# A change to a kernel

A Trainium2 kernel in Tile for eight cores. Each change is traced through the code before it is run; then its result is given, and at the end why.

## The inputs

From the reference program:

~~~python
kernel_name = 'mk_perceiver_d1_seqx_r2_02f293'
~~~

The reference program's inputs, by name, type and shape, before any split over the cores:

~~~text
x: bfloat16 [16, 64, 512]
ctx_768: bfloat16 [16, 512, 384]
L0_xattn_Wq: bfloat16 [512, 512]
L0_xattn_Wk: bfloat16 [384, 512]
L0_xattn_Wv: bfloat16 [384, 512]
L0_xattn_Wo: bfloat16 [512, 512]
L0_xattn_bo: bfloat16 [512]
L0_attn_Wq: bfloat16 [512, 512]
L0_attn_Wk: bfloat16 [512, 512]
L0_attn_Wv: bfloat16 [512, 512]
L0_attn_Wf: bfloat16 [16, 512]
L0_attn_Wg1: bfloat16 [32, 512]
L0_attn_Wg2: bfloat16 [512, 32]
L0_attn_ln_w: bfloat16 [512]
L0_attn_Wo: bfloat16 [512, 512]
L0_ffn_gate_w: bfloat16 [512, 8]
L0_ffn_w1: bfloat16 [8, 512, 2048]
L0_ffn_b1: bfloat16 [8, 2048]
L0_ffn_w2: bfloat16 [8, 2048, 512]
L0_ffn_b2: bfloat16 [8, 512]
~~~

## The kernel

This version passes the check below. Parts that the changes do not touch are left out, as marked.

~~~python
import numpy as np
import ml_dtypes
from concourse import bass, libnrt, mybir
from concourse import replica_groups as RG
from concourse.expressions import smin
BF = mybir.dt.bfloat16
F32 = mybir.dt.float32
I32 = mybir.dt.int32
U32 = mybir.dt.uint32
F16 = mybir.dt.float16
AF = mybir.ActivationFunctionType
OP = mybir.AluOpType
AX = mybir.AxisListType
ET = mybir.EngineType
CORES = ("core_a", "core_b", "hbm")
C0 = 320
PIECES = ((0, 2), (2, 4))
OB = 448
YW = OB + 1152
def input_shard_spec():
    return {
        "x": (CORES, None, None),
        "ctx_768": (CORES, None, None),
        "L0_ffn_w1": (CORES, None, None),
        "L0_ffn_w2": (CORES, None, None),
        "L0_ffn_b1": (CORES, None),
        "L0_attn_Wq": (CORES, None),
        "L0_attn_Wk": (CORES, None),
        "L0_attn_Wv": (CORES, None),
        "L0_attn_Wo": (CORES, None),
    }
def _consts():
    idx = np.arange(128)
    ustrict = (idx[:, None] < idx[None, :]).astype(np.float32)
    e64 = np.zeros((128, 64), np.float32)
    e64[idx, idx % 64] = 1.0
    e0 = e64.copy()
    e0[:, 0] = 0.0
    packed = np.concatenate([ustrict, np.ones((128, 128), np.float32), e64, e0], axis=1)
    return packed.astype(ml_dtypes.bfloat16)
def kernel(tc, ins, outs):
    nc = tc.nc
    V, S, G, PE, SY = nc.vector, nc.scalar, nc.gpsimd, nc.tensor, nc.sync
    out = outs[0].rearrange("b s d -> (b s) d")
    from contextlib import ExitStack
    ctx = ExitStack()
# ... lines 47 to 52 stand in the diff
        cst_d = nc.inline_tensor(pk, name="cst")
        iota_d = nc.inline_tensor(np.tile(np.arange(1, 1025, dtype=np.float16), (128, 1)), name="iotac")
        io8_d = nc.inline_tensor(np.tile(np.arange(8, dtype=np.uint32), (128, 1)), name="iota8")
        cst = cp.tile([128, pk.shape[1]], BF, name="cst")
        idt = cp.tile([128, 128], BF, name="idt")
        id_d = nc.inline_tensor(np.eye(128, dtype=np.float32).astype(ml_dtypes.bfloat16), name="identc")
        ident = idt[:, :]
        ustr = cst[:, 0:128]
        ones = cst[:, 128:256]
        e64 = cst[:, 256:320]
        e0 = cst[:, 320:384]
        iota = cp.tile([128, 1024], F16, name="iota")
        io8 = cp.tile([128, 8], U32, name="io8")
        NG = 1024 + 64
        gwall = ab.tile([128, 8, NG], BF, name="gwall")
        xall = cp.tile([128, 8, 512], BF, name="xall")
        mall = cp.tile([128, 8, 16], BF, name="mall")
        PW = [128 * (p[1] - p[0]) for p in PIECES]
        NP = len(PIECES)
        yall = [cp.tile([128, 8, w], BF, name=f"yall{i}") for i, w in enumerate(PW)]
        fall = [cp.tile([128, 8, w], BF, name=f"fall{i}") for i, w in enumerate(PW)]
        cc = ctx.enter_context(tc.collective(
            replica_groups=[list(range(8))], sems=3 + 2 * NP,
            shared_outs=[gwall[:], xall[:], mall[:]] + [t[:] for t in yall + fall]))
        ctxn = ab.tile([128, 8, 384], BF, name="ctxn")
        wkt = ab.tile([128, 3, 512], BF, name="wkt")
        wvt = ab.tile([128, 3, 512], BF, name="wvt")
        wqt = ab.tile([128, 4, 512], BF, name="wqt")
        wot = ab.tile([128, 4, 512], BF, name="wot")
        bot = ab.tile([1, 512], BF, name="bot")
        xb = cp.tile([128, 512], BF, name="xb")
        gwn = [ab.tile([128, 512], BF, name=f"gwn{i}") for i in range(2)]
        wfg = ab.tile([48, 512], BF, name="wfg")
        wg2 = ab.tile([128, 4, 32], BF, name="wg2")
        lnb = ab.tile([128, 512], BF, name="lnb")
        gatew = cp.tile([128, 4, 8], BF, name="gatew")
        gater = cp.tile([128, 8], BF, name="gater")
        b1n = cp.tile([16, 128], BF, name="b1n")
        b2n = cp.tile([8, 512], BF, name="b2n")
        w1 = cp.tile([128, 4, 2048], BF, name="w1")
        w2 = cp.tile([128, 16, 512], BF, name="w2")
        yT = cp.tile([128, 4, YW], BF, name="yT")
        hi = slice(64, 128)
        cin = ins["ctx_768"]
        SY.dma_start(out=idt[:], in_=id_d[:, :])
        S.dma_start(out=ctxn[:, 0:4, :], in_=cin[0].rearrange("(p n) d -> p n d", n=4))
        SY.dma_start(out=wkt[:], in_=ins["L0_xattn_Wk"].rearrange("(k p) f -> p k f", p=128))
        S.dma_start(out=ctxn[:, 4:8, :], in_=cin[1].rearrange("(p n) d -> p n d", n=4))
        SY.dma_start(out=xb[:], in_=ins["x"].rearrange("b s d -> (b s) d"))
        SY.dma_start(out=wqt[:], in_=ins["L0_xattn_Wq"].rearrange("(k p) f -> p k f", p=128))
        SY.dma_start(out=gwn[1][0:64, :], in_=ins["L0_attn_Wv"][:, :])
        SY.dma_start(out=gwn[1][64:128, :], in_=ins["L0_attn_Wo"][:, :])
        SY.dma_start(out=lnb[hi, :], in_=ins["L0_attn_ln_w"].rearrange("(o f) -> o f", o=1).to_broadcast([64, 512]))
        SY.dma_start(out=wvt[:], in_=ins["L0_xattn_Wv"].rearrange("(k p) f -> p k f", p=128))
        SY.dma_start(out=gwn[0][0:64, :], in_=ins["L0_attn_Wq"][:, :])
        SY.dma_start(out=gwn[0][64:128, :], in_=ins["L0_attn_Wk"][:, :])
        SY.dma_start(out=gatew[:], in_=ins["L0_ffn_gate_w"].rearrange("(k p) e -> p k e", p=128))
        SY.dma_start(out=cst[:], in_=cst_d[:, :])
        pid = nc.sync.partition_id()
        SY.dma_start(out=gater[hi, :], in_=ins["L0_ffn_gate_w"][bass.ds(pid * 64, 64), :])
        SY.dma_start(out=wfg[0:16, :], in_=ins["L0_attn_Wf"][:, :])
        SY.dma_start(out=wfg[16:48, :], in_=ins["L0_attn_Wg1"][:, :])
        SY.dma_start(out=wg2[:], in_=ins["L0_attn_Wg2"].rearrange("(k p) f -> p k f", p=128))
        SY.dma_start(out=wot[:], in_=ins["L0_xattn_Wo"].rearrange("(k p) f -> p k f", p=128))
        SY.dma_start(out=bot[:], in_=ins["L0_xattn_bo"].rearrange("(o f) -> o f", o=1))
        SY.dma_start(out=b1n[:], in_=ins["L0_ffn_b1"][0].rearrange("(k p) -> k p", p=128))
        SY.dma_start(out=b2n[:], in_=ins["L0_ffn_b2"][:, :])
# ... lines 120 to 127 stand in the diff
        def rsqrt(o, var, n=1):
            G.tensor_tensor(out=o, in0=var, in1=nhalf[:, 0:n], op=OP.pow)
        def stats(src, eps, nm):
            st = wk.tile([128, 6], F32, name="st" + nm)
            mv = wk.tile([128, 2], F32, name="mv" + nm)
            ve = wk.tile([128, 1], F32, name="ve" + nm)
            rs = wk.tile([128, 1], F32, name="rs" + nm)
            V.bn_stats(out=st[:], in_=src)
            V.bn_aggr(out=mv[:], in_=st[:])
            V.tensor_scalar(out=ve[:], in0=mv[:, 1:2], scalar1=eps, scalar2=None, op0=OP.add)
            rsqrt(rs[:], ve[:])
            return mv, rs
        def layernorm(src, dst, eps, nm):
            mv, rs = stats(src, eps, nm)
            V.tensor_scalar(out=dst, in0=src, scalar1=mv[:, 0:1], scalar2=rs[:], op0=OP.subtract, op1=OP.mult)
            return rs
        tog = [0]
        def evict(o, i):
            tog[0] ^= 1
            if tog[0]:
                V.tensor_copy(o, i)
            else:
                S.copy(o, i)
        def tp(dst_ps, src, k):
            PE.transpose(dst_ps, src, ident[0:k, 0:k])
        x2 = cp.tile([128, 512], F32, name="x2")
        x3 = cp.tile([128, 512], F32, name="x3")
        wfgT = ab.tile([128, 4, 48], BF, name="wfgT")
        wg2T = ab.tile([32, 512], BF, name="wg2T")
        b1T = cp.tile([128, 16], F32, name="b1T")
        gwmine = ab.tile([128, NG], BF, name="gwmine")
        gwc = cp.tile([128, 4, 8], F32, name="gwc")
        gch = cp.tile([128, 4, 8], BF, name="gch")
# ... lines 161 to 259 stand in the diff
                    b = b0 ^ u
                    p0 = 64 * u
# ... lines 262 to 296 stand in the diff
        px = ptile([128, 512])
# ... lines 298 to 363 stand in the diff
        V.tensor_reduce(out=rk[:], in_=k2[:].rearrange("p (h d) -> p h d", d=32), axis=AX.X, op=OP.add)
# ... lines 365 to 397 stand in the diff
        pb = ptile([128, 16, 32])
        for u in range(2):
            c = slice(8 * u, 8 * u + 8)
            V.tensor_tensor(out=am[:, c, :], in0=an[:, c, :], in1=dT[:, c, :], op=OP.mult)
            V.tensor_tensor(out=vs[:, c, :], in0=vg[:, 256 * u:256 * u + 256].rearrange("p (h d) -> p h d", d=32), in1=rk[:, c].unsqueeze(2).to_broadcast([128, 8, 32]), op=OP.mult)
            for h in range(8 * u, 8 * u + 8):
# ... lines 404 to 456 stand in the diff
        V.tensor_scalar(out=ofi[:, 0:8], in0=pof[0:1, :], scalar1=ofb[:], scalar2=None, op0=OP.add)
        V.tensor_copy(ofi[:, 8:9], ofb[:])
        slr = cp.tile([128, 8], F32, name="slr")
# ... lines 460 to 465 stand in the diff
            return ps.tile(shape, dt, name=name, tag="ph", bufs=4)
        def ytile(shape, name="py"):
            return ps.tile(shape, F32, name=name, tag="py", bufs=3)
        P = fp.tile([128, 8, 128], BF, name="P")
        for r in range(8):
            V.tensor_scalar(out=P[:, r, :], in0=iota[:, 0:128], scalar1=slr[:, r:r + 1], scalar2=None, op0=OP.is_equal)
        why = "counts of a 0/1 mask over 1024 tokens, plus a fixed base"
        cnt = nc.values_load(ofi[0:1, 7:8], min_val=0, max_val=OB + 1024, skip_runtime_bounds_check_because=why)
# ... lines 474 to 480 stand in the diff
            mw = fp.tile([128, 8], BF, name="mw")
            sw = fp.tile([128, 8], F32, name="sw")
            Pw = fp.tile([128, 8, 512], BF, name="Pw")
            xw = fp.tile([128, 4, 512], BF, name="xw")
            hw = fp.tile([128, 16, 512], BF, name="hw")
            pg_ = ytile([128, 8])
            V.tensor_tensor(out=mw[:], in0=mi[:], in1=mr, op=OP.subtract)
            PE.matmul(pg_[:], ustr, mr, start=True, stop=False)
            PE.matmul(pg_[:], ones, mw[:], start=False, stop=True)
            V.scalar_tensor_tensor(out=sw[:], in0=pg_[:], scalar=1.0, in1=mr, op0=OP.add, op1=OP.mult)
            with tc.For_i(0, 1024, 512) as c0:
                for r in range(8):
                    V.tensor_scalar(out=Pw[:, r, :], in0=iota[:, 0:512], scalar1=sw[:, r:r + 1], scalar2=None, op0=OP.is_equal)
                V.tensor_scalar(out=sw[:], in0=sw[:], scalar1=-512.0, scalar2=None, op0=OP.add)
                for d in range(4):
                    px_ = ytile([128, 512])
                    for r in range(8):
                        PE.matmul(px_[:], xall[:, r, 128 * d:128 * d + 128], Pw[:, r, :], start=r == 0, stop=r == 7)
                    V.tensor_copy(xw[:, d, :], px_[:])
                for f in range(16):
                    ph = ytile([128, 512])
                    for d in range(4):
                        PE.matmul(ph[:], w1[:, d, 128 * f:128 * f + 128], xw[:, d, :], start=d == 0, stop=d == 3)
                    S.activation(out=hw[:, f, :], in_=ph[:], func=AF.Gelu, bias=b1T[:, f:f + 1], scale=1.0)
                for d in range(4):
                    py_ = ytile([128, 512])
                    for f in range(16):
                        PE.matmul(py_[:], w2[:, f, 128 * d:128 * d + 128], hw[:, f, :], start=f == 0, stop=f == 15)
                    V.tensor_copy(yT[:, d, bass.ds(c0 + OB, 512)], py_[:])
        xg = fp.tile([128, 4, C0], BF, name="xg")
        hT = fp.tile([128, 16, C0], BF, name="hT")
        ysend = [fp.tile([128, 8, w], BF, name=f"ysend{i}") for i, w in enumerate(PW)]
        pwT = fp.tile([128, 8, 128], BF, name="pwT")
        wT = fp.tile([8, 128], BF, name="wT")
        for d in range(4):
            for r in range(8):
                dst = pgx[d][:, 0:128] if r == 0 else pgx[d][:, bass.ds(win[r], 128)]
                PE.matmul(dst, xall[:, r, 128 * d:128 * d + 128], P[:, r, :], start=False, stop=r == 7)
            evict(xg[:, d, :], pgx[d][:, 0:C0])
        for f in range(16):
            ph = htile([128, C0])
            for d in range(4):
                PE.matmul(ph[:], w1[:, d, 128 * f:128 * f + 128], xg[:, d, :], start=d == 0, stop=d == 3)
            S.activation(out=hT[:, f, :], in_=ph[:], func=AF.Gelu, bias=b1T[:, f:f + 1], scale=1.0)
        dlt = cp.tile([128, 1], F32, name="dlt")
        V.scalar_tensor_tensor(out=dlt[:], in0=m8[:, 0:1], scalar=m8[:, 1:2], in1=rs4[:], op0=OP.subtract, op1=OP.mult)
        S.activation(out=dlt[:], in_=dlt[:], func=AF.Tanh, scale=0.5)
        wa = cp.tile([128, 2], F32, name="wa")
        V.tensor_scalar(out=wa[:, 0:1], in0=dlt[:], scalar1=0.5, scalar2=0.5, op0=OP.mult, op1=OP.add)
        V.tensor_scalar(out=wa[:, 1:2], in0=dlt[:], scalar1=-0.5, scalar2=0.5, op0=OP.mult, op1=OP.add)
        W = cp.tile([128, 8], F32, name="W")
        V.tensor_scalar(out=M12[:, 0], in0=M12[:, 0], scalar1=wa[:, 0:1], scalar2=None, op0=OP.mult)
        V.scalar_tensor_tensor(out=W[:], in0=M12[:, 1], scalar=wa[:, 1:2], in1=M12[:, 0], op0=OP.mult, op1=OP.add)
        Wb = cp.tile([128, 8], BF, name="Wb")
        V.tensor_copy(Wb[:], W[:])
        plc = ps.tile([128, 8], F32, name="plc", tag="sm", bufs=1)
        PE.matmul(plc[:], ustr, msend[:, :, 0], start=True, stop=True)
        sll = cp.tile([128, 8], F32, name="sll")
        V.scalar_tensor_tensor(out=sll[:], in0=plc[:], scalar=1.0, in1=msend[:, :, 0], op0=OP.add, op1=OP.mult)
        pw = fp.tile([128, 8, 128], BF, name="pw")
        for e in range(8):
            V.tensor_scalar(out=pw[:, e, :], in0=iota[:, 0:128], scalar1=sll[:, e:e + 1], scalar2=W[:, e:e + 1], op0=OP.is_equal, op1=OP.mult)
        ptw = ps.tile([128, 8, 128], BF, name="ptw", tag="sm", bufs=1)
        for e in range(8):
            tp(ptw[:, e, :], pw[:, e, :], 128)
        V.tensor_copy(pwT[:], ptw[:])
        ptw2 = ps.tile([8, 128], BF, name="ptw2", tag="sm", bufs=1)
        tp(ptw2[:], Wb[:], 128)
        V.tensor_copy(wT[:], ptw2[:])
        for i in range(NP):
            G.memset(fall[i][:, 1:8, :], 0.0)
        def out_mm(i, fs, pys):
            for f in fs:
                for d in range(*PIECES[i]):
                    PE.matmul(pys[d - PIECES[i][0]][:], w2[:, f, 128 * d:128 * d + 128], hT[:, f, :], start=f == 0, stop=f == 15)
        def send_back(i):
            lo, up = PIECES[i]
            n = up - lo
            q = 8 // n if n in (1, 2, 4) else 2
            for r0 in range(0, 8, q):
                pt = htile([128, q, PW[i]], BF)
                for r in range(r0, r0 + q):
                    for d in range(lo, up):
                        PE.transpose(pt[:, r - r0, 128 * (d - lo):128 * (d - lo) + 128], yT[:, d, bass.ds(offs[r], 128)], ident)
                evict(ysend[i][:, r0:r0 + q, :], pt[:])
            return cc.remote_dma_broadcast_einops(yall[i][:], ysend[i][:], remote_sem=cc.sems[3 + i], rearrange="R p S f -> S p R f")
        def finish(i, inc):
            lo, up = PIECES[i]
            cc.wait_inc(cc.sems[3 + i], inc, acquire=[yall[i][:]])
# ... lines 570 to 573 left out
            V.tensor_tensor(out=fall[i][:, 0, :], in0=pf[:], in1=x3[:, 128 * lo:128 * up], op=OP.add)
        inca = []
        for i in range(NP):
            pys = [ytile([128, C0]) for d in range(*PIECES[i])]
            out_mm(i, range(8), pys)
            if i:
                inca.append(send_back(i - 1))
            out_mm(i, range(8, 16), pys)
            for d in range(*PIECES[i]):
                evict(yT[:, d, 0:C0], pys[d - PIECES[i][0]][:])
        inca.append(send_back(NP - 1))
        for i in range(NP):
            finish(i, inca[i])
        for arm in tc.SwitchCoreId([ET.Pool], n=128):
            rk_ = arm.logical % 8
            base = arm.logical - rk_
            dst = int(RG.logical_to_physical_core_id(base))
            pa_ = libnrt.PhysicalAddress.from_phys(dst)
            if rk_:
                for i in range(NP):
                    cc.remote_dma(fall[i][:, rk_, :], fall[i][:, 0, :], remote_sem=cc.sems[3 + NP + i], pid=pa_.pnc, routing_id=pa_.rid,
                                  dma_engine_mask=RG.get_dma_mask_from_physical(arm.pa.phys, dst))
            else:
                tot = sum(bin(RG.get_dma_mask_from_physical(int(RG.logical_to_physical_core_id(base + r)), dst)).count("1") for r in range(1, 8))
                for i in range(NP):
                    cc.wait_inc(cc.sems[3 + NP + i], tot, acquire=[fall[i][:]])
        for i, (lo, up) in enumerate(PIECES):
            SY.dma_start(out=out[:, 128 * lo:128 * up].rearrange("(r p) f -> p r f", p=128), in_=fall[i][:])
~~~

## The check

Each version is built for the chip and then run in the instruction-level simulator with its race detector on. The run must end, and the outputs must be finite and agree with the reference within bounds. A version can fail by a data race, a semaphore race, a deadlock, NaN or inf, wrong values, a read of memory that it has not written, or a refusal by the build. The simulator fills memory that was never written with NaN and refuses most reads of bytes that still belong to an earlier tile. Tile gives a tile its slot at its first write; tiles of one tag take their slots in the order in which the code first writes them, while other ready work may be reordered; a deadlock over slots is found when the kernel is built.

## Change 1, to the kernel above

~~~diff
--- before.py
+++ after.py
@@ -47,6 +47,7 @@
     with ctx:
         cp = ctx.enter_context(tc.sbuf_pool(name="persist", bufs=1))
         wk = ctx.enter_context(tc.sbuf_pool(name="work", bufs=2))
+        order = ctx.enter_context(ExitStack())
         abctx = ExitStack()
         ab = abctx.enter_context(tc.sbuf_pool(name="ab", bufs=1))
         pk = _consts()
@@ -120,8 +121,9 @@
         SY.dma_start(out=iota[:], in_=iota_d[:, :])
         SY.dma_start(out=io8[:], in_=io8_d[:, :])
         nhalf = cp.tile([128, 16], F32, name="nhalf")
-        zer = cp.tile([128, 512], BF, name="zer")
+        zer = cp.tile([128, 128], BF, name="zer")
         V.memset(zer[:], 0.0)
+        zmov = zer[:, 0:1].to_broadcast([128, 512])
         G.memset(nhalf[:], -0.5)
         G.memset(yT[:, :, C0:C0 + 128], 0.0)
         G.memset(yT[:, :, OB + 1024:YW], 0.0)
@@ -161,99 +163,86 @@
         gcl = cp.tile([128, 4, 8], BF, name="gcl")
         psctx = ExitStack()
         ps = psctx.enter_context(tc.psum_pool(name="psA", bufs=1))
+        order.enter_context(tc.manual_schedule(engines={ET.PE, ET.DVE, ET.Activation, ET.Pool}))
         def ptile(shape, dt=F32, name="mm"):
             return ps.tile(shape, dt, name=name, tag="mm", bufs=6)
-        def ttile(shape, name="pt"):
-            return ps.tile(shape, BF, name=name, tag="pt", bufs=2)
-        def transpose4(src, dst, ev=None):
-            pt = ttile([128, 4, 128])
-            for k in range(4):
-                tp(pt[:, k, :], src[:, 128 * k:128 * k + 128], 128)
-            (ev or V.tensor_copy)(dst, pt[:])
-        wrm = ptile([128, 512])
-        for i in range(8):
-            PE.matmul(wrm[:], zer[:, 0:128], zer[:], start=True, stop=True)
+        def ttile(shape, name="pt", dt=BF):
+            return ps.tile(shape, dt, name=name, tag="pt", bufs=2)
+        def transpose4(src, ncol=4, c0=0):
+            pt = ttile([128, ncol, 128])
+            for k in range(ncol):
+                tp(pt[:, k, :], src[:, c0 + 128 * k:c0 + 128 * k + 128], 128)
+            return pt
+        def warm(n):
+            wrm = ptile([128, 512])
+            for _ in range(n):
+                PE.matmul(wrm[:], zer[:, :], zmov, start=True, stop=True)
         ctxT = ab.tile([128, 3, 1024], BF, name="ctxT")
         kT = ab.tile([128, 4, 2, 512], BF, name="kT")
         vv = ab.tile([128, 8, 512], BF, name="vv")
         xn = ab.tile([128, 512], BF, name="xn")
         xnT = ab.tile([128, 4, 128], BF, name="xnT")
-        def ctx_t(b):
-            for d in range(3):
-                pt = ttile([128, 4, 128])
-                for n in range(4):
-                    tp(pt[:, n, :], ctxn[:, 4 * b + n, 128 * d:128 * d + 128], 128)
-                evict(ctxT[:, d, 512 * b:512 * b + 512], pt[:].rearrange("p a b -> p (a b)"))
-        def kproj(b):
-            for m in range(4):
-                pk_ = ptile([128, 512])
-                for d in range(3):
-                    PE.matmul(pk_[:], wkt[:, d, 128 * m:128 * m + 128], ctxT[:, d, 512 * b:512 * b + 512], start=d == 0, stop=d == 2)
-                evict(kT[:, m, b, :], pk_[:])
-        def vproj(n):
+        DC, AC = V.tensor_copy, S.copy
+        def ctx_t(b, d, ev):
+            pt = ttile([128, 4, 128])
+            for n in range(4):
+                tp(pt[:, n, :], ctxn[:, 4 * b + n, 128 * d:128 * d + 128], 128)
+            ev(ctxT[:, d, 512 * b:512 * b + 512], pt[:].rearrange("p a b -> p (a b)"))
+        def kmm(pk_, m, b, d):
+            PE.matmul(pk_[:], wkt[:, d, 128 * m:128 * m + 128], ctxT[:, d, 512 * b:512 * b + 512], start=d == 0, stop=d == 2)
+        def vproj(n, ev):
             pv = ptile([128, 512])
             for d in range(3):
                 PE.matmul(pv[:], ctxT[:, d, 128 * n:128 * n + 128], wvt[:, d, :], start=d == 0, stop=d == 2)
-            (V.tensor_copy if n in (0, 1) else S.copy)(vv[:, n, :], pv[:])
-        ctx_t(0)
-        kproj(0)
-        ctx_t(1)
-        layernorm(xb[:], xn[:], 1e-5, "1")
-        kproj(1)
-        transpose4(xn, xnT[:])
+            ev(vv[:, n, :], pv[:])
+        warm(9)
+        wof = ab.tile([128, 512], F32, name="wof")
+        G.tensor_tensor(out=gwn[1][hi, :], in0=gwn[1][hi, :], in1=lnb[hi, :], op=OP.mult)
+        ctx_t(0, 0, DC)
+        ctx_t(0, 1, AC)
+        ctx_t(0, 2, DC)
+        pks = [ptile([128, 512]) for _ in range(4)]
+        for d in range(2):
+            for m in range(4):
+                kmm(pks[m], m, 0, d)
+        ctx_t(1, 0, AC)
+        ctx_t(1, 1, DC)
+        for m in range(4):
+            kmm(pks[m], m, 0, 2)
+            (AC, DC, AC, DC)[m](kT[:, m, 0, :], pks[m][:])
+        ctx_t(1, 2, AC)
+        mv1, rs1 = stats(xb[:], 1e-5, "1")
+        def k1(m, ev):
+            pk_ = ptile([128, 512])
+            for d in range(3):
+                kmm(pk_, m, 1, d)
+            ev(kT[:, m, 1, :], pk_[:])
+        k1(0, AC)
+        k1(1, DC)
+        V.tensor_scalar(out=xn[:], in0=xb[:], scalar1=mv1[:, 0:1], scalar2=rs1[:], op0=OP.subtract, op1=OP.mult)
+        k1(2, AC)
+        pt = transpose4(xn)
+        DC(xnT[:], pt[:])
+        k1(3, AC)
         qT = ab.tile([128, 4, 128], BF, name="qT")
         pq = ptile([128, 4, 128])
         for m in range(4):
             for k in range(4):
                 PE.matmul(pq[:, m, :], wqt[:, k, 128 * m:128 * m + 128], xnT[:, k, :], start=k == 0, stop=k == 3)
         V.tensor_scalar(out=qT[:], in0=pq[:], scalar1=0.125, scalar2=None, op0=OP.mult)
-        def centre(src, dst, rows, nm):
-            m_ = wk.tile([128, 1], F32, name="cm" + nm)
-            V.tensor_reduce(out=m_[rows, :], in_=src, axis=AX.X, op=OP.add)
-            G.tensor_scalar(out=m_[rows, :], in0=m_[rows, :], scalar1=1.0 / 512, scalar2=None, op0=OP.mult)
-            G.tensor_scalar(out=dst, in0=src, scalar1=m_[rows, :], scalar2=None, op0=OP.subtract)
-        al = slice(0, 128)
-        wof = ab.tile([128, 512], F32, name="wof")
-        G.tensor_tensor(out=wof[hi, :], in0=gwn[1][hi, :], in1=lnb[hi, :], op=OP.mult)
-        centre(wof[hi, :], gwn[1][hi, :], hi, "o")
-        centre(gwn[0][:], gwn[0][:], al, "a")
-        centre(gwn[1][0:64, :], gwn[1][0:64, :], slice(0, 64), "v")
-        centre(wfg[:], wfg[:], slice(0, 48), "f")
-        dht = ab.tile([128, 16, 64], BF, name="dht")
-        G.tensor_copy(dht[:], e64.unsqueeze(1).to_broadcast([128, 16, 64]))
-        pgm = ptile([128, 8])
-        for k in range(4):
-            PE.matmul(pgm[:], ones, gatew[:, k, :], start=k == 0, stop=k == 3)
-        gmean = cp.tile([128, 8], F32, name="gmean")
-        S.activation(out=gmean[:], in_=pgm[:], func=AF.Copy, scale=1.0 / 512)
-        grc = cp.tile([128, 8], F32, name="grc")
-        grh = cp.tile([128, 2, 8], BF, name="grh")
-        G.tensor_tensor(out=grc[hi, :], in0=gater[hi, :], in1=gmean[hi, :], op=OP.subtract)
-        G.tensor_copy(grh[hi, 0, :], grc[hi, :])
-        G.tensor_tensor(out=grh[hi, 1, :], in0=grc[hi, :], in1=grh[hi, 0, :], op=OP.subtract)
-        pwg = ptile([128, 4, 8])
-        for k in range(4):
-            for j in range(2):
-                PE.matmul(pwg[:, k, :], gwn[1][hi, 128 * k:128 * k + 128], grh[hi, j, :], start=j == 0, stop=j == 1)
-        for i in range(2):
-            pt = ttile([128, 4, 128])
-            for k in range(4):
-                tp(pt[:, k, :], gwn[i][:, 128 * k:128 * k + 128], 128)
-            evict(gwmine[:, 512 * i:512 * i + 512], pt[:].rearrange("p a b -> p (a b)"))
-        S.copy(gwmine[:, 1024:1056], pwg[:].rearrange("p a b -> p (a b)"))
-        V.tensor_tensor(out=gwmine[:, 1056:1088], in0=pwg[:].rearrange("p a b -> p (a b)"), in1=gwmine[:, 1024:1056], op=OP.subtract)
-        incg = cc.remote_dma_broadcast_einops(gwall[:], gwmine[:], remote_sem=cc.sems[0], repeat="R p f -> S p R f")
-        V.tensor_copy(w1[0:1, 0, 0:1], gwmine[0:1, 1087:1088])
-        V.tensor_copy(w2[0:1, 0, 0:1], gwmine[0:1, 1087:1088])
-        SY.dma_start(out=w1[:], in_=ins["L0_ffn_w1"][0].rearrange("(k p) f -> p k f", p=128))
-        SY.dma_start(out=w2[:], in_=ins["L0_ffn_w2"][0].rearrange("(k p) f -> p k f", p=128))
-        cc.wait_inc(cc.sems[0], incg, acquire=[gwall[:]])
-        gv = gwall[:, :, 0:1024].rearrange("p r (a k m o) -> p r a k m o", a=2, k=4, m=2)
-        gwg = gwall[:, :, 1024:1088].rearrange("p r (j c) -> p c r j", j=2)
+        cm = ab.tile([128, 4], F32, name="cm")
+        cmb = ab.tile([128, 4], BF, name="cmb")
+        jk = ab.tile([128, 512], BF, name="jk")
+        for i, (t, n) in enumerate(((gwn[0], 128), (gwn[1], 128), (wfg, 48))):
+            S.activation(out=jk[0:n, :], in_=t[0:n, :], func=AF.Copy, accum_out=cm[0:n, i:i + 1])
+            G.tensor_scalar(out=cmb[0:n, i:i + 1], in0=cm[0:n, i:i + 1], scalar1=-1.0 / 512, scalar2=None, op0=OP.mult)
+        vproj(0, DC)
+        vproj(1, AC)
         rsum = ab.tile([128, 8], F32, name="rsum")
         rrec = ab.tile([128, 8], F32, name="rrec")
         attnT = ab.tile([128, 8, 4, 128], BF, name="attnT")
-        for g in range(4):
+        ats = {}
+        def score(g):
             sps = [ptile([128, 512]) for _ in range(2)]
             for b0 in range(2):
                 for u in range(2):
@@ -262,35 +251,77 @@
                     PE.matmul(sps[u][64 * b:64 * b + 64, :], qT[p0:p0 + 64, g, 64 * b:64 * b + 64], kT[p0:p0 + 64, g, b, :], start=True, stop=True)
             for u in range(2):
                 h = 2 * g + u
-                sp = sps[u]
                 nm = wk.tile([128, 1], F32, name="nm", bufs=4)
-                V.tensor_reduce(out=nm[:], in_=sp[:], axis=AX.X, op=OP.max, negate=True)
-                at = wk.tile([128, 512], BF, name="at", bufs=3)
-                S.activation(out=at[:], in_=sp[:], func=AF.Exp, bias=nm[:], scale=1.0, accum_out=rsum[:, h:h + 1])
-                pt = ttile([128, 4, 128])
-                for n in range(4):
-                    tp(pt[:, n, :], at[:, 128 * n:128 * n + 128], 128)
-                V.tensor_copy(attnT[:, h, :, :], pt[:])
-                vproj(h)
-        V.reciprocal(rrec[:], rsum[:])
-        junk = wk.tile([1, 1], F32, name="junk")
-        S.activation(out=junk[:], in_=rsum[0:1, 7:8], func=AF.Silu)
-        pt = ttile([128, 4, 48])
+                V.tensor_reduce(out=nm[:], in_=sps[u][:], axis=AX.X, op=OP.max, negate=True)
+                at = wk.tile([128, 512], BF, name="at", bufs=4)
+                S.activation(out=at[:], in_=sps[u][:], func=AF.Exp, bias=nm[:], scale=1.0, accum_out=rsum[:, h:h + 1])
+                ats[h] = at
+        def attn_t(h):
+            pt = transpose4(ats[h])
+            DC(attnT[:, h, :, :], pt[:])
+        score(0)
+        pgm = ptile([128, 8])
         for k in range(4):
-            tp(pt[:, k, :], wfg[:, 128 * k:128 * k + 128], 48)
-        evict(wfgT[:], pt[:])
+            PE.matmul(pgm[:], ones, gatew[:, k, :], start=k == 0, stop=k == 3)
+        gmean = cp.tile([128, 8], F32, name="gmean")
+        grc = cp.tile([128, 8], F32, name="grc")
+        grh = cp.tile([128, 2, 8], BF, name="grh")
+        V.tensor_scalar(out=gmean[:], in0=pgm[:], scalar1=1.0 / 512, scalar2=None, op0=OP.mult)
+        G.tensor_tensor(out=grc[hi, :], in0=gater[hi, :], in1=gmean[hi, :], op=OP.subtract)
+        G.tensor_copy(grh[hi, 0, :], grc[hi, :])
+        G.tensor_tensor(out=grh[hi, 1, :], in0=grc[hi, :], in1=grh[hi, 0, :], op=OP.subtract)
+        for i in range(2):
+            pt = ptile([128, 4, 128])
+            for k in range(4):
+                PE.matmul(pt[:, k, :], gwn[i][:, 128 * k:128 * k + 128], ident, start=True, stop=False)
+                PE.matmul(pt[:, k, :], cmb[:, i:i + 1].to_broadcast([128, 128]), ident, start=False, stop=True)
+            (DC, AC)[i](gwmine[:, 512 * i:512 * i + 512], pt[:].rearrange("p a b -> p (a b)"))
+        vproj(2, AC)
+        pwg = ptile([128, 4, 8])
+        for k in range(4):
+            for j in range(2):
+                PE.matmul(pwg[:, k, :], gwn[1][hi, 128 * k:128 * k + 128], grh[hi, j, :], start=j == 0, stop=False)
+                PE.matmul(pwg[:, k, :], cmb[hi, 1:2].to_broadcast([64, 128]), grh[hi, j, :], start=False, stop=j == 1)
+        AC(gwmine[:, 1024:1056], pwg[:].rearrange("p a b -> p (a b)"))
+        V.tensor_tensor(out=gwmine[:, 1056:1088], in0=pwg[:].rearrange("p a b -> p (a b)"), in1=gwmine[:, 1024:1056], op=OP.subtract)
+        incg = cc.remote_dma_broadcast_einops(gwall[:], gwmine[:], remote_sem=cc.sems[0], repeat="R p f -> S p R f")
+        V.tensor_copy(w1[0:1, 0, 0:1], gwmine[0:1, 1087:1088])
+        V.tensor_copy(w2[0:1, 0, 0:1], gwmine[0:1, 1087:1088])
+        SY.dma_start(out=w1[:], in_=ins["L0_ffn_w1"][0].rearrange("(k p) f -> p k f", p=128))
+        SY.dma_start(out=w2[:], in_=ins["L0_ffn_w2"][0].rearrange("(k p) f -> p k f", p=128))
+        dht = ab.tile([128, 16, 64], BF, name="dht")
+        G.tensor_copy(dht[:], e64.unsqueeze(1).to_broadcast([128, 16, 64]))
+        G.tensor_tensor(out=gwc[:], in0=gatew[:], in1=gmean[:].unsqueeze(1).to_broadcast([128, 4, 8]), op=OP.subtract)
+        G.tensor_copy(gch[:], gwc[:])
+        G.tensor_tensor(out=gcl[:], in0=gwc[:], in1=gch[:], op=OP.subtract)
+        gv = gwall[:, :, 0:1024].rearrange("p r (a k m o) -> p r a k m o", a=2, k=4, m=2)
+        gwg = gwall[:, :, 1024:1088].rearrange("p r (j c) -> p c r j", j=2)
+        score(1)
+        attn_t(0)
+        vproj(3, DC)
+        attn_t(1)
+        score(2)
+        vproj(4, AC)
+        attn_t(2)
+        vproj(5, DC)
+        attn_t(3)
+        score(3)
+        pt = ttile([128, 4, 48], dt=F32)
+        for k in range(4):
+            PE.matmul(pt[:, k, :], wfg[:, 128 * k:128 * k + 128], ident[0:48, 0:48], start=True, stop=False)
+            PE.matmul(pt[:, k, :], cmb[0:48, 2:3].to_broadcast([48, 128]), ident[0:48, 0:48], start=False, stop=True)
+        DC(wfgT[:], pt[:])
+        vproj(6, AC)
+        attn_t(4)
+        vproj(7, AC)
+        attn_t(5)
+        V.reciprocal(rrec[:, 0:4], rsum[:, 0:4])
         pt2 = ttile([32, 4, 128])
         for k in range(4):
             tp(pt2[:, k, :], wg2[:, k, :], 128)
-        evict(wg2T[:], pt2[:].rearrange("p a b -> p (a b)"))
-        pt3 = ttile([128, 16])
-        tp(pt3[:], b1n[:], 16)
-        evict(b1T[:], pt3[:])
-        G.tensor_tensor(out=gwc[:], in0=gatew[:], in1=gmean[:].unsqueeze(1).to_broadcast([128, 4, 8]), op=OP.subtract)
-        G.tensor_copy(gch[:], gwc[:])
-        G.tensor_tensor(out=gcl[:], in0=gwc[:], in1=gch[:], op=OP.subtract)
+        DC(wg2T[:], pt2[:].rearrange("p a b -> p (a b)"))
         po = ptile([128, 8, 64])
-        for h in range(8):
+        def av(h):
             for n in range(4):
                 for b in range(2):
                     PE.matmul(po[64 * b:64 * b + 64, h, :], attnT[:, h, n, 64 * b:64 * b + 64], vv[:, 4 * b + n, 64 * h:64 * h + 64], start=n == 0, stop=n == 3)
@@ -298,66 +329,85 @@
         pxt = ptile([128, 4, 128])
         on = ab.tile([128, 512], BF, name="on")
         oT = ab.tile([128, 4, 128], BF, name="oT")
+        def on_half(u):
+            c = slice(256 * u, 256 * u + 256)
+            V.tensor_tensor(out=on[:, c].rearrange("p (h d) -> p h d", d=64), in0=po[:, 4 * u:4 * u + 4, :], in1=rrec[:, 4 * u:4 * u + 4].unsqueeze(2).to_broadcast([128, 4, 64]), op=OP.mult)
+        def ot_half(u):
+            pt = transpose4(on, 2, 256 * u)
+            DC(oT[:, 2 * u:2 * u + 2, :], pt[:])
+        for h in range(4):
+            av(h)
+        attn_t(6)
+        on_half(0)
+        attn_t(7)
+        V.reciprocal(rrec[:, 4:8], rsum[:, 4:8])
+        av(4)
+        av(5)
         PE.matmul(px[:], ident, xb[:], start=True, stop=False)
         PE.matmul(px[:], ones[0:1, :], bot[:], start=False, stop=False)
-        for u in range(2):
-            c = slice(256 * u, 256 * u + 256)
-            V.tensor_tensor(out=on[:, c].rearrange("p (h d) -> p h d", d=64), in0=po[:, 4 * u:4 * u + 4, :], in1=rrec[:, 4 * u:4 * u + 4].unsqueeze(2).to_broadcast([128, 4, 64]), op=OP.mult)
-            pt = ttile([128, 2, 128])
-            for k in range(2):
-                tp(pt[:, k, :], on[:, 256 * u + 128 * k:256 * u + 128 * k + 128], 128)
-            S.copy(oT[:, 2 * u:2 * u + 2, :], pt[:])
-            for k in range(2 * u, 2 * u + 2):
-                PE.matmul(px[:], oT[:, k, :], wot[:, k, :], start=False, stop=k == 3)
+        ot_half(0)
+        av(6)
+        av(7)
+        on_half(1)
+        junk = wk.tile([1, 1], F32, name="junk")
+        S.activation(out=junk[:], in_=rsum[0:1, 7:8], func=AF.Silu)
         for m in range(4):
             c = slice(128 * m, 128 * m + 128)
-            PE.matmul(pxt[:, m, :], xb[:, c], ident, start=True, stop=False)
+            PE.matmul(pxt[:, m, :], xb[:, c], ident, start=m == 0, stop=False)
             PE.matmul(pxt[:, m, :], bot[:, c], ones[0:1, :], start=False, stop=False)
-            for k in range(4):
-                PE.matmul(pxt[:, m, :], wot[:, k, c], oT[:, k, :], start=False, stop=k == 3)
+        for k in range(2):
+            PE.matmul(px[:], oT[:, k, :], wot[:, k, :], start=False, stop=False)
+        ot_half(1)
+        for m in range(4):
+            c = slice(128 * m, 128 * m + 128)
+            for k in range(2):
+                PE.matmul(pxt[:, m, :], wot[:, k, c], oT[:, k, :], start=False, stop=False)
+        for k in range(2, 4):
+            PE.matmul(px[:], oT[:, k, :], wot[:, k, :], start=False, stop=k == 3)
+        for m in range(4):
+            c = slice(128 * m, 128 * m + 128)
+            for k in range(2, 4):
+                PE.matmul(pxt[:, m, :], wot[:, k, c], oT[:, k, :], start=False, stop=m == 3 and k == 3)
         x2T = ab.tile([128, 2, 4, 128], BF, name="x2T")
-        S.copy(x2T[:, 0], pxt[:])
+        AC(x2T[:, 0], pxt[:])
         mv2, rs2 = stats(px[:], 1e-5, "2")
-        psctx.close()
-        psctx = ExitStack()
-        ps = psctx.enter_context(tc.psum_pool(name="psB", bufs=1))
-        def ptile(shape, dt=F32, name="mm"):
-            return ps.tile(shape, dt, name=name, tag="mm", bufs=4)
-        def ttile(shape, name="pt"):
-            return ps.tile(shape, BF, name=name, tag="pt", bufs=2)
+        cc.wait_inc(cc.sems[0], incg, acquire=[gwall[:]])
         xT = x2T[:, 0]
         rh2 = ab.tile([128, 1], F32, name="rh2")
         V.tensor_scalar(out=rh2[:], in0=rs2[:], scalar1=0.5, scalar2=None, op0=OP.mult)
-        pz = ptile([128, 16])
+        pz = ttile([128, 16], dt=F32)
         for k in range(4):
             PE.matmul(pz[:], xT[:, k, :], wfgT[:, k, 0:16], start=k == 0, stop=k == 3)
-        nat = []
-        for a, i in ((0, 1), (0, 0)):
+        def proj(a, i):
             pp = ptile([128, 8, 64])
             for k in range(4):
                 PE.matmul(pp[:], xT[:, k, :], gv[:, :, a, k, i, :], start=k == 0, stop=k == 3)
-            nat.append(pp)
+            return pp[:].rearrange("p r o -> p (r o)")
+        pk_, pq_ = proj(0, 1), proj(0, 0)
         sg = ab.tile([128, 16], F32, name="sg")
+        sh = ab.tile([128, 16], BF, name="sh")
+        sl = ab.tile([128, 16], BF, name="sl")
         S.activation(out=sg[:], in_=pz[:], func=AF.Tanh, scale=rh2[:])
         V.tensor_scalar(out=sg[:], in0=sg[:], scalar1=0.5, scalar2=0.5, op0=OP.mult, op1=OP.add)
-        sh = ab.tile([128, 16], BF, name="sh")
-        sl = ab.tile([128, 16], BF, name="sl")
-        V.tensor_copy(sh[:], sg[:])
+        DC(sh[:], sg[:])
         V.tensor_tensor(out=sl[:], in0=sg[:], in1=sh[:], op=OP.subtract)
+        pg = ttile([32, 128], dt=F32)
+        for k in range(4):
+            PE.matmul(pg[:], wfgT[:, k, 16:48], xT[:, k, :], start=k == 0, stop=k == 3)
         kn = ab.tile([128, 512], BF, name="kn")
         qn = ab.tile([128, 512], BF, name="qn")
-        S.activation(out=kn[:], in_=nat[0][:].rearrange("p r o -> p (r o)"), func=AF.Silu, scale=rs2[:])
-        S.activation(out=qn[:], in_=nat[1][:].rearrange("p r o -> p (r o)"), func=AF.Silu, scale=rs2[:])
-        pd = ps.tile([128, 16, 64], F32, name="pd", tag="pd", bufs=1)
+        S.activation(out=kn[:], in_=pk_, func=AF.Silu, scale=rs2[:])
+        S.activation(out=qn[:], in_=pq_, func=AF.Silu, scale=rs2[:])
+        pds = [ptile([128, 8, 64]) for _ in range(2)]
         for h in range(16):
             for j, s_ in enumerate((sh, sl)):
                 for b in range(2):
                     r = slice(64 * b, 64 * b + 64)
-                    PE.matmul(pd[r, h, :], s_[r, h:h + 1].to_broadcast([64, 64]), e0[r, :], start=j == 0, stop=j == 1)
+                    PE.matmul(pds[h // 8][r, h % 8, :], s_[r, h:h + 1].to_broadcast([64, 64]), e0[r, :], start=j == 0, stop=j == 1)
+        g1T = ab.tile([32, 128], BF, name="g1T")
+        AC(g1T[:], pg[:])
         kgT = ab.tile([128, 4, 128], BF, name="kgT")
         qgT = ab.tile([128, 4, 128], BF, name="qgT")
-        transpose4(kn, kgT[:], S.copy)
-        transpose4(qn, qgT[:], S.copy)
         k2 = ab.tile([128, 512], BF, name="k2")
         rk = ab.tile([128, 16], F32, name="rk")
         V.tensor_tensor(out=k2[:], in0=kn[:], in1=kn[:], op=OP.mult)
@@ -365,33 +415,44 @@
         V.tensor_scalar(out=rk[:], in0=rk[:], scalar1=1e-24, scalar2=None, op0=OP.max)
         rsqrt(rk[:, 0:8], rk[:, 0:8], 8)
         rsqrt(rk[:, 8:16], rk[:, 8:16], 8)
+        pt = transpose4(kn)
+        AC(kgT[:], pt[:])
+        pt = transpose4(qn)
+        AC(qgT[:], pt[:])
         dT = ab.tile([128, 16, 64], BF, name="dT")
-        for u in range(2):
-            c = slice(8 * u, 8 * u + 8)
-            V.tensor_tensor_scan(out=dT[:, c, :].rearrange("p h t -> p (h t)"), data0=pd[:, c, :].rearrange("p h t -> p (h t)"), data1=dht[:, c, :].rearrange("p h t -> p (h t)"), initial=0.0, op0=OP.mult, op1=OP.add)
-        pvv = ptile([128, 8, 64])
-        for k in range(4):
-            PE.matmul(pvv[:], xT[:, k, :], gv[:, :, 1, k, 0, :], start=k == 0, stop=k == 3)
+        def scan(u):
+            V.tensor_tensor_scan(out=dT[:, 8 * u:8 * u + 8, :].rearrange("p h t -> p (h t)"), data0=pds[u][:].rearrange("p h t -> p (h t)"),
+                                 data1=dht[:, 8 * u:8 * u + 8, :].rearrange("p h t -> p (h t)"), initial=0.0, op0=OP.mult, op1=OP.add)
+        scan(0)
+        scan(1)
+        pv_ = proj(1, 0)
         vg = ab.tile([128, 512], BF, name="vg")
-        S.activation(out=vg[:], in_=pvv[:].rearrange("p r o -> p (r o)"), func=AF.Silu, scale=rs2[:])
-        pg = ptile([32, 128])
-        for k in range(4):
-            PE.matmul(pg[:], wfgT[:, k, 16:48], xT[:, k, :], start=k == 0, stop=k == 3)
-        g1T = ab.tile([32, 128], BF, name="g1T")
-        S.copy(g1T[:], pg[:])
+        S.activation(out=vg[:], in_=pv_, func=AF.Silu, scale=rs2[:])
         pgg = ptile([128, 512])
         PE.matmul(pgg[:], g1T[:], wg2T[:], start=True, stop=True)
+        an = ab.tile([128, 16, 64], BF, name="an")
+        anv = an[:].rearrange("p (g j) t -> p j g t", j=4)
+        pas = []
+        for j2 in range(2):
+            pa = ptile([128, 2, 4, 64])
+            for g in range(4):
+                for j in range(2):
+                    q = 32 * (2 * j2 + j)
+                    for b in range(2):
+                        PE.matmul(pa[64 * b:64 * b + 64, j, g, :], kgT[q:q + 32, g, 64 * b:64 * b + 64], qgT[q:q + 32, g, 64 * b:64 * b + 64], start=True, stop=True)
+            pas.append(pa)
+        for j2 in range(2):
+            AC(anv[:, 2 * j2:2 * j2 + 2], pas[j2][:])
         tg = ab.tile([128, 512], BF, name="tg")
         S.activation(out=tg[:], in_=pgg[:], func=AF.Tanh, scale=rh2[:])
-        an = ab.tile([128, 16, 64], BF, name="an")
-        anv = an[:].rearrange("p (g j) t -> p j g t", j=4)
-        for j in range(4):
-            pa = ptile([128, 4, 64])
-            for g in range(4):
-                for b in range(2):
-                    PE.matmul(pa[64 * b:64 * b + 64, g, :], kgT[32 * j:32 * j + 32, g, 64 * b:64 * b + 64], qgT[32 * j:32 * j + 32, g, 64 * b:64 * b + 64], start=True, stop=True)
-            S.copy(anv[:, j], pa[:])
         S.activation(out=junk[:], in_=tg[0:1, 0:1], func=AF.Gelu)
+        AC(x2[:], px[:])
+        wgs = ab.tile([128, 32], F32, name="wgs")
+        wgh = ab.tile([128, 2, 32], BF, name="wgh")
+        pt3 = ttile([128, 16])
+        tp(pt3[:], b1n[:], 16)
+        AC(b1T[:], pt3[:])
+        warm(4)
         am = ab.tile([128, 16, 64], BF, name="am")
         vs = ab.tile([128, 16, 32], BF, name="vs")
         og = ab.tile([128, 512], BF, name="og")
@@ -404,53 +465,53 @@
                 for b in range(2):
                     r = slice(64 * b, 64 * b + 64)
                     PE.matmul(pb[r, h, :], am[r, h, :], vs[r, h, :], start=True, stop=True)
-        S.copy(x2[:], px[:])
+        V.scalar_tensor_tensor(out=og[:], in0=tg[:], scalar=1.0, in1=pb[:].rearrange("p h d -> p (h d)"), op0=OP.add, op1=OP.mult)
+        ogT = ab.tile([128, 4, 128], BF, name="ogT")
+        pt = transpose4(og)
+        AC(ogT[:], pt[:])
+        mv3, rs3 = stats(og[:], 4e-5, "3")
         V.tensor_tensor(out=x2T[:, 1], in0=pxt[:], in1=x2T[:, 0], op=OP.subtract)
+        V.tensor_reduce(out=wgs[:], in_=gwg, axis=AX.XY, op=OP.add)
+        AC(wgh[:, 0, :], wgs[:])
+        V.tensor_tensor(out=wgh[:, 1, :], in0=wgs[:], in1=wgh[:, 0, :], op=OP.subtract)
         pxl = ptile([128, 8])
         for j, (i, gc) in enumerate(((0, gch), (0, gcl), (1, gch))):
             for k in range(4):
                 PE.matmul(pxl[:], x2T[:, i, k, :], gc[:, k, :], start=j == 0 and k == 0, stop=j == 2 and k == 3)
         lx = cp.tile([128, 8], F32, name="lx")
-        S.copy(lx[:], pxl[:])
-        wgs = ab.tile([128, 32], F32, name="wgs")
-        wgh = ab.tile([128, 2, 32], BF, name="wgh")
-        V.tensor_reduce(out=wgs[:], in_=gwg, axis=AX.XY, op=OP.add)
-        G.tensor_copy(wgh[:, 0, :], wgs[:])
-        G.tensor_tensor(out=wgh[:, 1, :], in0=wgs[:], in1=wgh[:, 0, :], op=OP.subtract)
-        V.scalar_tensor_tensor(out=og[:], in0=tg[:], scalar=1.0, in1=pb[:].rearrange("p h d -> p (h d)"), op0=OP.add, op1=OP.mult)
-        ogT = ab.tile([128, 4, 128], BF, name="ogT")
-        transpose4(og, ogT[:], S.copy)
-        mv3, rs3 = stats(og[:], 4e-5, "3")
+        AC(lx[:], pxl[:])
+        py = ptile([128, 8, 64])
+        for k in range(4):
+            PE.matmul(py[:], ogT[:, k, :], gv[:, :, 1, k, 1, :], start=k == 0, stop=k == 3)
         pl = ptile([128, 8])
         for j in range(2):
             for k in range(4):
                 PE.matmul(pl[:], ogT[:, k, :], wgh[:, j, 8 * k:8 * k + 8], start=j == 0 and k == 0, stop=j == 1 and k == 3)
-        py = ptile([128, 8, 64])
-        for k in range(4):
-            PE.matmul(py[:], ogT[:, k, :], gv[:, :, 1, k, 1, :], start=k == 0, stop=k == 3)
         lg = cp.tile([128, 8], F32, name="lg")
         m8 = cp.tile([128, 8], F32, name="m8")
         i8 = cp.tile([128, 8], U32, name="i8")
         M12 = cp.tile([128, 2, 8], F32, name="M12")
         msend = cp.tile([128, 8, 16], BF, name="msend")
+        V.scalar_tensor_tensor(out=x3[:], in0=py[:].rearrange("p r o -> p (r o)"), scalar=rs3[:], in1=x2[:], op0=OP.mult, op1=OP.add)
+        mv4, rs4 = stats(x3[:], 1e-5, "4")
         V.scalar_tensor_tensor(out=lg[:], in0=pl[:], scalar=rs3[:], in1=lx[:], op0=OP.mult, op1=OP.add)
         V.max(out=m8[:], in_=lg[:])
         V.max_index(out=i8[:], in_max=m8[:], in_values=lg[:])
         V.tensor_tensor(out=M12[:], in0=io8[:].unsqueeze(1).to_broadcast([128, 2, 8]), in1=i8[:, 0:2].unsqueeze(2).to_broadcast([128, 2, 8]), op=OP.is_equal)
         V.tensor_tensor(out=msend[:], in0=M12[:, 0].unsqueeze(2).to_broadcast([128, 8, 16]), in1=M12[:, 1].unsqueeze(2).to_broadcast([128, 8, 16]), op=OP.add)
         inc1 = cc.remote_dma_broadcast_einops(mall[:], msend[:], remote_sem=cc.sems[1], rearrange="R p S f -> S p R f")
-        V.scalar_tensor_tensor(out=x3[:], in0=py[:].rearrange("p r o -> p (r o)"), scalar=rs3[:], in1=x2[:], op0=OP.mult, op1=OP.add)
         mine = cp.tile([128, 512], BF, name="mine")
-        rs4 = layernorm(x3[:], mine[:], 1e-5, "4")
+        V.tensor_scalar(out=mine[:], in0=x3[:], scalar1=mv4[:, 0:1], scalar2=rs4[:], op0=OP.subtract, op1=OP.mult)
         inc0 = cc.remote_dma_broadcast_einops(xall[:], mine[:], remote_sem=cc.sems[2], repeat="R p f -> S p R f")
+        warm(6)
         cc.wait_inc(cc.sems[1], inc1, acquire=[mall[:]])
         mr = mall[:, :, 0]
         mi = cp.tile([128, 8], BF, name="mi")
         V.tensor_tensor_scan(out=mi[:], data0=ones[:, 0:8], data1=mr, initial=0.0, op0=OP.mult, op1=OP.add)
+        plr = ptile([128, 8])
+        PE.matmul(plr[:], ustr, mr, start=True, stop=True)
         pof = ptile([128, 8])
         PE.matmul(pof[:], ones, mi[:], start=True, stop=True)
-        plr = ptile([128, 8])
-        PE.matmul(plr[:], ustr, mr, start=True, stop=True)
         ofb = cp.tile([1, 1], F32, name="ofb")
         ofi = cp.tile([1, 9], I32, name="ofi")
         V.tensor_scalar(out=ofb[:], in0=pof[0:1, 7:8], scalar1=C0 + 0.5, scalar2=float(OB), op0=OP.is_gt, op1=OP.mult)
@@ -460,6 +521,7 @@
         V.scalar_tensor_tensor(out=slr[:], in0=plr[:], scalar=1.0, in1=mr, op0=OP.add, op1=OP.mult)
         psctx.close()
         abctx.close()
+        order.close()
         fp = ctx.enter_context(tc.sbuf_pool(name="ffnp", bufs=1))
         ps = ctx.enter_context(tc.psum_pool(name="psC", bufs=1))
         def htile(shape, dt=F32, name="ph"):
@@ -474,7 +536,7 @@
         offs = [nc.values_load(ofi[0:1, r:r + 1], engines=[ET.PE], min_val=0, max_val=OB + 1024, skip_runtime_bounds_check_because=why) for r in (8, 0, 1, 2, 3, 4, 5, 6)]
         pgx = [htile([128, 512]) for d in range(4)]
         for d in range(4):
-            PE.matmul(pgx[d][:], zer[0:1, 0:128], zer[0:1, :], start=True, stop=False)
+            PE.matmul(pgx[d][:], zer[:, :], zmov, start=True, stop=False)
         win = [None] + [nc.snap(smin(o, C0), engines=[ET.PE], min_val=0, max_val=C0) for o in offs[1:]]
         cc.wait_inc(cc.sems[2], inc0, acquire=[xall[:]])
         with tc.If(cnt > C0):
~~~

### Trace

1. Hunks in order.
 - `order`, an ExitStack, is added.
 - `zer` shrinks to [128,128], with `zmov` a step-0 [128,512] view.
 - `manual_schedule` covers PE, DVE, Activation and Pool. Pool psA (`mm` 6 banks, `pt` 2 banks) now serves everything up to `psctx.close()`; psB and its `pd` tag go.
 - `warm`, `transpose4`, `ctx_t`, `kmm` and `vproj` are rewritten.
 - Centring moves into matmuls through `cm`/`cmb`.
 - Attention is split into `score`, `attn_t` and `av`, with `at` at 4 slots.
 - `pxt` uses one start flag; `wait_inc` on sems[0] moves later.
 - `pds` replaces `pd`; `pas` packs two j per tile.
 - The gate and x3 tail is reordered; `pgx` is zeroed with K=128.

2. `zer`: is every printed read still covered? `warm` and `pgx` read `zer[:, :]` and `zmov`, both inside the memset [128,128]. lhsT is [128,128] and the moving operand [128,512], so the output is a 512-column fp32 tile, one bank. Printed uses all fit.

3. Centring: is the algebra the same? For `gwn[i]`, the first matmul gives out[f,p] = gwn[p,f]. The second has lhsT[p,f] = cmb[p], so it adds cmb[p] = -sum/512. `G.tensor_tensor(out=gwn[1][hi, :]...)` is emitted before the ACT sum, so the sum sees the product. `cm` is fp32. For k=0 the order is start, accumulate, stop, and only then does k=1 start; its bit clear leaves k=0's data in place. `pwg` is likewise closed for each k. `wfg` uses 48 rows with `ident[0:48, 0:48]`. Rounding the small mean to bf16 costs far less than the weight rounding already present. Values hold.

4. `pxt`: does `start=m == 0` leave m=1..3 accumulating onto stale data? The m=0 matmul writes 128 partitions, so it clears the whole bank on all four quadrants. The first write to m=1 then finds clear bits and overwrites; m=3 does the same. This is the idiom the Trainium skill's PSUM page gives for groups in one bank with disjoint columns. The `bot` and `oT` matmuls then add.

5. `at` slots, 4: at0 and at1 come from score(0), at2 and at3 from score(1). score(2) needs the slots of at0 and at1, and `attn_t(0)` and `attn_t(1)` stand before it. score(3) needs at2 and at3, and `attn_t(2)` and `attn_t(3)` stand before it. No cycle.

6. `mm` slots under program order: a deadlock needs a first write whose free slot is released only by a later instruction.
 - Early: wrm, four pks and k1(0) make six. k1(1) takes wrm's slot, whose last access is on PE.
 - Middle: two sps, then pgm, each evicted in place.
 - Late: px and pxt stay live. pk_ and pq_ make four, pds0 and pds1 six. `pv_` comes after `kn` and `qn` have read pk_ and pq_, so two slots are free for pv_ and pgg.
 - pas0 and pas1 come after `scan(0)` and `scan(1)`, which release both pds.
 - `AC(x2[:], px[:])` precedes warm(4) and pb.
 With the free-pool allocation that Tile uses, no slot cycle shows.

7. `pt` slots, 2: pz is read by `sg` before `pg`. `AC(g1T[:], pg[:])` precedes the transposes of kn and qn. Every other pt tile is evicted at once.

8. The deferred wait: do gwall reads come before it? `gv` and `gwg` are views only. `proj` and the `wgs` reduce both follow `cc.wait_inc(cc.sems[0], incg, ...)`. The broadcast reads gwmine after both `pwg` writers. Closed by the acquire.

9. `po`: on_half(0) on DVE reads columns 0-3 between av(3) and av(4) in one bank. These are two different engines, and Tile serializes same-bank pairs of two engines within a tensor. The start flags in av(4) clear bits only.

10. `pds`: row tile 64b writes output partitions 64b..64b+63. The two row tiles share a bank but lie in different quadrants. The PSUM page measures different quadrants of one bank as clean for pairs of engines; its row-tile error is for one bank × quadrant. `pb` has the same shape.

11. `score`: u=0 uses rows 0-63 and u=1 rows 64-127, but `sps[u]` gives each row tile its own bank. Closed by that index.

12. `pas`: are the row tiles still apart? The removed code allocated `pa = ptile([128, 4, 64])` inside `for j in range(4)`, so each j had its own bank. Now `pa = ptile([128, 2, 4, 64])` is 2 × 4 × 64 × 4 = 2048 bytes, exactly one bank, and `q = 32 * (2 * j2 + j)` varies inside it.
 By hand, j2=0, g=0:
 - j=0, b=0: rows 0-31, output partitions 0-63, columns 0-63.
 - j=0, b=1: rows 0-31, partitions 64-127.
 - j=1, b=0: rows 32-63, partitions 0-63, columns 256-319 of the same bank.
 - j=1, b=1: rows 32-63, partitions 64-127.
 For g=1, j=0 returns to rows 0-31 while the j=1 matmul may be in flight. At the last trip, j2=1, g=3, the pair is rows 64-95 and 96-127, again in one bank and the same quadrants.

13. Does anything hold these apart? They are all PE instructions, and manual order fixes only issue order. The TensorE page says matmuls on distinct row groups run concurrently, with starts about 4 ns apart; each of these streams 64 columns, far longer. Completion in program order does not stop both from writing the bank in the same cycle. The PSUM page says two TensorE writes from different row tiles of one tiling mode into one bank × quadrant raise PSUM_COLLISION at 4 or more fp32 columns. Tile gives two TensorE instructions queue order only, which does not suffice across row tiles. `start=True, stop=True` on disjoint columns is no protection, since the conflict is by bank and quadrant.

14. Do other tiles mix row tiles in one bank? `px` and `pxt` mix K=1 with K=128, but a K=128 matmul occupies every row group, so it shares rows with the K=1 one. The K=1 `bot` matmuls in `pxt` are all on row 0. In `pwg` every matmul is on rows 64-127. For `pt` of wfg, every matmul is on rows 0-47. Only `pas` has disjoint row tiles in one bank × quadrant.

15. The tail: rs4 and mv4 are defined before `mine`; `lx` precedes `lg`; m8 is written before `V.max_index`. plr and pof are read by slr and ofi before `psctx.close()`. `order.close()` after the pools touches no tile. `wof` is now never accessed.

16. Weighing: values, slots and the moved wait hold. The one finding is the `pa` packing: unordered writes from row tiles 0/32 and then 64/96 into one bank and quadrant, met on every schedule because PE order is fixed. The doubt is whether the simulator models row-tile concurrency; if it does not, the version would pass. The forecast is a PSUM bank conflict, in class B.

Verdict before the run: it fails with a data race (chance of passing: 36 in 100).

### Result

The version failed with a data race.

~~~text
concourse.bass_interp.WorkerRaceCondition: Worker process crashed during simulation: 1 (exit code 1), 2 (exit code 1), 3 (exit code 1), 4 (exit code 1), 5 (exit code 1), 6 (exit code 1), 7 (exit code 1), 8 (exit code 1)
Worker 1 raised bass_rust.PsumBankConflict: PSUM bank conflict (core 0): PE WRITE(mm_801) and the earlier PE WRITE(mm_801) both use PSUM bank 2, partitions 0-31, and nothing orders them: the earlier instruction is PE instruction #778 and engine PE is only synchronized with PE instructions through #766. PSUM collision: two Tensor Engine matmuls from different row tiles (stationary operands at SBUF partitions 0 and 32, tiling mode 32x64) write the same PSUM bank quadrant (partitions 0-63 and 0-63) without ordering. The PE array runs different row tiles of one tiling mode concurrently; on trn2 th [cut]
Prior Instruction I-802 :  PE Matmult wait:S[Activation_88]>=34 out=[dt.float32@mm_801_set:[[512, 64], [1, 64]]] in=[dt.bfloat16@qgT_768_set:[[512, 32], [1, 64]], dt.bfloat16@kgT_767_set:[[512, 32], [1, 64]]] start_tensor_calc=True stop_tensor_calc=True tile_size=(32, 64) tile_position=(0, 0) ldweights=False  layer=timed_kernel
Current Instruction I-804 :  PE Matmult out=[dt.float32@mm_801_set+256:[[512, 64], [1, 64]]] in=[dt.bfloat16@qgT_768_set+16384:[[512, 32], [1, 64]], dt.bfloat16@kgT_767_set+16384:[[512, 32], [1, 64]]] start_tensor_calc=True stop_tensor_calc=True tile_size=(32, 64) tile_position=(32, 0) ldweights=False  layer=timed_kernel
Prior Instruction Traceback:
File "kernel.py", line 442, in kernel
PE.matmul(pa[64 * b:64 * b + 64, j, g, :], kgT[q:q + 32, g, 64 * b:64 * b + 64], qgT[q:q + 32, g, 64 * b:64 * b + 64], start=True, stop=True)
~~~

## Trying a fix

Steps 12 and 13 found this fault. In `mm_801`, a `pa` tile, I-802 (`tile_position=(0, 0)`) and I-804 (`tile_position=(32, 0)`, columns +256) write bank 2, partitions 0-31, unordered; the message is cut after "trn2 th". Each j needs its own bank, evicted inside the loop.

~~~diff
--- before.py
+++ after.py
@@ -433,15 +433,11 @@
         an = ab.tile([128, 16, 64], BF, name="an")
         anv = an[:].rearrange("p (g j) t -> p j g t", j=4)
-        pas = []
-        for j2 in range(2):
-            pa = ptile([128, 2, 4, 64])
+        for j in range(4):
+            pa = ptile([128, 4, 64])
+            q = 32 * j
             for g in range(4):
-                for j in range(2):
-                    q = 32 * (2 * j2 + j)
-                    for b in range(2):
-                        PE.matmul(pa[64 * b:64 * b + 64, j, g, :], kgT[q:q + 32, g, 64 * b:64 * b + 64], qgT[q:q + 32, g, 64 * b:64 * b + 64], start=True, stop=True)
-            pas.append(pa)
-        for j2 in range(2):
-            AC(anv[:, 2 * j2:2 * j2 + 2], pas[j2][:])
+                for b in range(2):
+                    PE.matmul(pa[64 * b:64 * b + 64, g, :], kgT[q:q + 32, g, 64 * b:64 * b + 64], qgT[q:q + 32, g, 64 * b:64 * b + 64], start=True, stop=True)
+            AC(anv[:, j], pa[:])
         tg = ab.tile([128, 512], BF, name="tg")
         S.activation(out=tg[:], in_=pgg[:], func=AF.Tanh, scale=rh2[:])
~~~

Each `pa` now holds one row tile in its own bank, and a reused bank is first read out by Activation. The risk is slots: `px`, `pxt` and `pgg` are live, so the four `pa` tiles share three slots. The fourth reuses one freed by an earlier `AC(anv[:, j], pa[:])`, which precedes it in program order, so no cycle should arise. A fault hidden in the reordered tail remains possible, but a pass is likely. Chance of passing: 83 in 100.

The patched version passed the check.

The pass confirms that one `ptile([128, 4, 64])` per `j` cures the fault, since each `pa` tile is written by one row tile only; the slot forecast held as well. The patched version was not run on a chip. It gives up the packing of two `j` values into one bank, so `anv` is filled by four copies again instead of two. The rest of the change stays.

## Why change 1 failed

The rule is in the Trainium skill's PSUM page: different row tiles may not write one bank and quadrant at the same time. Queue order, which is all that Tile and the manual PE order give, does not keep them apart. Before the change, one `ptile([128, 4, 64])` per `j` did, because two live tiles never share a bank.

A chip would be harmed: the PSUM page measured error 1004 for such writes at 4 or more fp32 columns, and these write 64.

The trace in hindsight. Steps 12 and 13 decided it: they recounted the bank as 2048 bytes and refused issue order as protection. The message names the pair that step 12 wrote out by hand.

Step 16's doubt, whether the simulator models row-tile concurrency, is settled: it does. Steps 10 and 14, which cleared `pds` and the other shared banks, fit the patched version, which keeps those lines and passes the simulator. Step 6's slot reasoning for the `pas` tiles fits the failing build, which reached simulation. The trace named no second fault, and the run of the patched version showed none.

To carry over. When a change packs matmuls with different stationary start partitions (`q` of 0, 32, 64, 96) into one PSUM tile, check that no two row tiles of one tiling mode write the same bank and 32-partition quadrant with only queue order between them. Disjoint columns and PE program order do not separate them.
